# A change to a kernel

A Trainium2 kernel in Tile for eight cores. Each change is traced through the code before it is run; then its result is given, and at the end why.

## The inputs

From the reference program:

~~~python
kernel_name = 'mk_macaron_d1_jaxref_r8_a8f6b9'
_drawn_inputs = setup_float32
def setup_float32(seed: int=0):
    np.random.seed(seed)
    _w = jnp.asarray
    def _L0_attn_setup():
        import jax, jax.numpy as jnp
        import numpy as np
        B, L = (2, 512)
        D_MODEL, D_INNER, D_STATE, D_CONV, DT_RANK = (128, 256, 16, 4, 64)
        EPS = 1e-05
        key = jax.random.key(0)
        ks = jax.random.split(key, 8)
        s = lambda k, shape, scale=0.02: jax.random.normal(k, shape, jnp.float32) * scale
        A_init = jnp.tile(jnp.arange(1, D_STATE + 1, dtype=jnp.float32), (D_INNER, 1))
        return {'x': jax.random.normal(ks[0], (B, L, D_MODEL), jnp.float32), 'W_in': s(ks[1], (D_MODEL, 2 * D_INNER)), 'conv_w': s(ks[2], (D_INNER, D_CONV), 0.2), 'conv_b': jnp.zeros((D_INNER,), jnp.float32), 'W_x': s(ks[3], (D_INNER, DT_RANK + 2 * D_STATE)), 'W_dt': s(ks[4], (DT_RANK, D_INNER), 0.1), 'b_dt': jnp.full((D_INNER,), -4.6, jnp.float32), 'A_log': jnp.log(A_init), 'D_skip': jnp.ones((D_INNER,), jnp.float32), 'W_out': s(ks[5], (D_INNER, D_MODEL)), 'ln_g': jnp.ones((D_MODEL,), jnp.float32), 'ln_b': jnp.zeros((D_MODEL,), jnp.float32)}
    _L0_attn_in = _L0_attn_setup()
    def _L0_ffn_setup():
        import jax, jax.numpy as jnp
        import numpy as np
        B, S, DIM, FFN, E = (4, 256, 128, 512, 8)
        key = jax.random.key(0)
        k0, k1, k2, k3 = jax.random.split(key, 4)
        scale = 0.02
        return {'hidden_states': jax.random.normal(k0, (B, S, DIM), jnp.float32), 'router_w': jax.random.normal(k1, (DIM, E), jnp.float32) * scale, 'router_b': jnp.zeros((E,), jnp.float32), 'w1': jax.random.normal(k2, (E, DIM, 2 * FFN), jnp.float32) * scale, 'w2': jax.random.normal(k3, (E, FFN, DIM), jnp.float32) * scale}
    _L0_ffn_in = _L0_ffn_setup()
    _d = {'L0_attn_x': _L0_attn_in['x'], 'L0_attn_W_in': _L0_attn_in['W_in'], 'L0_attn_conv_w': _L0_attn_in['conv_w'], 'L0_attn_conv_b': _L0_attn_in['conv_b'], 'L0_attn_W_x': _L0_attn_in['W_x'], 'L0_attn_W_dt': _L0_attn_in['W_dt'], 'L0_attn_b_dt': _L0_attn_in['b_dt'], 'L0_attn_A_log': _L0_attn_in['A_log'], 'L0_attn_D_skip': _L0_attn_in['D_skip'], 'L0_attn_W_out': _L0_attn_in['W_out'], 'L0_attn_ln_g': _L0_attn_in['ln_g'], 'L0_attn_ln_b': _L0_attn_in['ln_b'], 'L0_ffn_router_w': _L0_ffn_in['router_w'], 'L0_ffn_router_b': _L0_ffn_in['router_b'], 'L0_ffn_w1': _L0_ffn_in['w1'], 'L0_ffn_w2': _L0_ffn_in['w2']}
    _x0 = _d['L0_attn_x']
    _d['L0_attn_x'] = jax.random.normal(jax.random.fold_in(jax.random.key(0), 1), (2, 1024, 128), dtype=_x0.dtype)
    del _x0
    return _d
def setup_float32(seed=0):
    import zlib
    import numpy as np
    out = dict(_drawn_inputs(seed))
    spreads = {'L0_attn_conv_b': (0.0, 0.1),
     'L0_attn_b_dt': (-4.599999904632568, 0.6),
     'L0_attn_D_skip': (1.0, 0.2),
     'L0_attn_ln_g': (1.0, 0.2),
     'L0_attn_ln_b': (0.0, 0.1),
     'L0_ffn_router_b': (0.0, 0.8)}
    factors = {'L0_attn_W_x': 8.0,
     'L0_attn_W_dt': 8.0,
     'L0_attn_A_log': 8.0,
     'L0_ffn_router_w': 8.0,
     'L0_ffn_w1': 8.0,
     'L0_ffn_w2': 8.0}
    for name, (base, spread) in spreads.items():
        noise = np.random.default_rng([zlib.crc32(name.encode()), seed]).standard_normal(out[name].shape)
        drawn = base * np.exp(spread * noise) if base else spread * noise
        out[name] = jnp.asarray(drawn.astype(out[name].dtype))
    for name, factor in factors.items():
        out[name] = (out[name] * factor).astype(out[name].dtype)
    return out
def setup_inputs():
    return {k: jnp.asarray(v).astype(jnp.bfloat16) for k, v in setup_float32(0).items()}
~~~

## The kernel

This version passes the check below.

~~~python
import concourse.bass as bass
from concourse import mybir
from concourse.libnrt import (
    PhysicalAddress,
    get_dma_mask_from_physical,
    logical_to_physical_core_id,
)
from concourse.kernels.custom_comms.operand import DstId, remote_transfer
F32 = mybir.dt.float32
F16 = mybir.dt.float16
BF = mybir.dt.bfloat16
U32 = mybir.dt.uint32
I32 = mybir.dt.int32
ACTF = mybir.ActivationFunctionType
ALU = mybir.AluOpType
POOL = mybir.EngineType.Pool
PEE = mybir.EngineType.PE
P = 128
T = 256
NE = 8
S = 16
SH = 8
BL = 64
NOV = 3
NB = NE + NOV
SLOTS = NB * BL
NG = NE // 2 + NOV
ENG = 16
MINE = 1024
RM = 12582912.0
ACTE = mybir.EngineType.Activation
DVEE = mybir.EngineType.DVE
def input_shard_spec():
    return {
        "L0_attn_x": ("core_a", ("core_b", "hbm"), None),
        "L0_attn_A_log": (("core_b", "hbm"), None),
        "L0_attn_W_dt": (None, ("core_b", "hbm")),
        "L0_attn_b_dt": (("core_b", "hbm"),),
    }
def phys_of(arm, rank):
    base = arm.logical - arm.logical % 8
    return logical_to_physical_core_id(base + rank, arm.node_id_4, trn_type="TRN2")
def engines(ps, pds, per):
    taken, out = 0, []
    for pd in pds:
        free = get_dma_mask_from_physical(ps, pd) & ~taken
        mine = [e for e in range(ENG) if free >> e & 1][:per]
        assert len(mine) == per
        m = sum(1 << e for e in mine)
        taken |= m
        out.append(m)
    return out
def send(tcc, arm, moves, sem, per):
    ps = arm.pa.phys
    pds = [phys_of(arm, r) for r, _, _ in moves]
    masks = engines(ps, pds, per)
    tr = []
    for (r, src, dst), pd, m in zip(moves, pds, masks):
        pa = PhysicalAddress.from_phys(pd)
        tr.append(
            remote_transfer(
                dst_ids=[DstId(rid=pa.rid, pnc=pa.pnc)],
                dma_engine_mask=m,
                remote_sem=sem.sem,
                src=src,
                dst=dst,
            )
        )
    tcc.remote_dma_fused(tr)
def kernel(tc, ins, outs):
    nc = tc.nc
    with (
        tc.tile_pool(name="sb", bufs=1) as sb,
        tc.tile_pool(name="rot", bufs=3) as rot,
        tc.tile_pool(name="dr", bufs=1, space=bass.MemoryType.DRAM) as dr,
        tc.manual_schedule(engines={ACTE, POOL, PEE, DVEE}),
    ):
        build(tc, nc, ins, outs, sb, rot, dr)
def build(tc, nc, ins, outs, sb, rot, dr):
    V, A, G, PE, SP = nc.vector, nc.scalar, nc.gpsimd, nc.tensor, nc.sync
    full = lambda t: t[tuple(slice(None) for _ in t.shape)]
    g = lambda k: full(ins["L0_attn_" + k])
    r = lambda k: full(ins["L0_ffn_" + k])
    out = full(outs[0])
    def st(name, shape, dt=F16):
        return sb.tile(shape, dt, name=name)
    def psum(name):
        return tc.tile_pool(name=name, bufs=1, space=bass.MemoryType.PSUM)
    def mm(o, l, x, a=True, z=True):
        PE.matmul(o, lhsT=l, rhs=x, start=a, stop=z)
    LNEXP = "natural_log_exp_and_others"
    x_sb = st("x_sb", [P, 2, P], BF)
    SP.dma_start(out=x_sb[:], in_=g("x")[0].rearrange("(p j) d -> p j d", j=2))
    rw = st("rw", [P, NE], BF)
    A.dma_start(out=rw[:], in_=r("router_w"))
    rb = st("rb", [P, NE], BF)
    SP.dma_start(out=rb[:], in_=r("router_b").partition_broadcast(P))
    A.preload_act_table_set(LNEXP)
    w1 = st("w1", [P, NE, 1024], BF)
    w2 = st("w2", [P, NE, 4, P], BF)
    for e in range(0, NE, 2):
        SP.dma_start(out=w1[:, e:e + 2, :], in_=r("w1")[e:e + 2].rearrange("e p f -> p e f"))
    for e in range(0, NE, 2):
        SP.dma_start(out=w2[:, e:e + 2], in_=r("w2")[e:e + 2].rearrange("e (p k) d -> p e k d", k=4))
    w_in = st("w_in", [P, 512], BF)
    SP.dma_start(out=w_in[:], in_=g("W_in"))
    cw = st("cw", [P, 256, 4], BF)
    SP.dma_start(out=cw[:], in_=g("conv_w").partition_broadcast(P))
    w_x = st("w_x", [P, 2, 96], BF)
    SP.dma_start(out=w_x[:], in_=g("W_x").rearrange("(h p) c -> p h c", p=P))
    w_dt = st("w_dt", [64, 2, 64], BF)
    SP.dma_start(out=w_dt[:], in_=g("W_dt").unsqueeze(1).to_broadcast([64, 2, 64]))
    a_log = st("a_log", [P, SH], BF)
    for hf in range(2):
        SP.dma_start(out=a_log[hf * 64:(hf + 1) * 64, :], in_=g("A_log")[:, hf * SH:(hf + 1) * SH])
    w_out = st("w_out", [P, 2, P], BF)
    SP.dma_start(out=w_out[:], in_=g("W_out").rearrange("(h p) c -> p h c", p=P))
    vecs = st("vecs", [2, 3, P], BF)
    for i, k in enumerate(("conv_b", "D_skip")):
        SP.dma_start(out=vecs[:, i, :], in_=g(k).rearrange("(h p) -> h p", p=P))
    for hf in range(2):
        SP.dma_start(out=vecs[0:1, 2, hf * 64:(hf + 1) * 64], in_=g("b_dt").unsqueeze(0))
    ln_g = st("ln_g", [P, P], BF)
    SP.dma_start(out=ln_g[:], in_=g("ln_g").partition_broadcast(P))
    ln_b = st("ln_b", [P, P], BF)
    SP.dma_start(out=ln_b[:], in_=g("ln_b").partition_broadcast(P))
    imprecise = dict(allow_small_or_imprecise_dtypes=True)
    ones16 = st("ones16", [P, P])
    V.memset(ones16[:], 1.0)
    fill = st("fill", [P, 256])
    V.memset(fill[:], 0.0)
    eps = st("eps", [P, 1], F32)
    V.memset(eps[:], 1e-5)
    nrm8 = st("nrm8", [P, NE], F32)
    V.memset(nrm8[:], -RM)
    id16 = st("id16", [P, P])
    G.affine_select(out=id16[:], in_=ones16[:], pattern=[[-1, P]], compare_op=ALU.is_equal,
                    fill=0.0, base=0, channel_multiplier=1)
    dconst = st("dconst", [P, NE], F32)
    G.iota(dconst[:], pattern=[[-BL, NE]], base=NE * BL - BL, channel_multiplier=0, **imprecise)
    V.tensor_scalar(dconst[:], dconst[:], BL * RM, None, ALU.add)
    U16 = st("U16", [P, P])
    G.affine_select(out=U16[:], in_=ones16[:], pattern=[[1, P]], compare_op=ALU.is_gt,
                    fill=0.0, base=0, channel_multiplier=-1)
    G.affine_select(out=U16[:], in_=U16[:], pattern=[[1, P]], compare_op=ALU.not_equal,
                    fill=float(-MINE), base=0, channel_multiplier=-1)
    iota8 = st("iota8", [P, NE], U32)
    G.iota(iota8[:], pattern=[[1, NE]], base=0, channel_multiplier=0)
    e64 = st("e64", [P, 2, NE])
    G.iota(e64[:, 0, :], pattern=[[BL, NE]], base=MINE, channel_multiplier=0, **imprecise)
    G.memset(e64[:, 1, :], -BL / 2)
    G.affine_select(out=e64[:], in_=e64[:], pattern=[[0, 2], [0, NE]], compare_op=ALU.is_equal,
                    fill=0.0, base=0, channel_multiplier=1)
    iotaB = st("iotaB", [P, BL])
    G.iota(iotaB[:], pattern=[[1, BL]], base=-MINE, channel_multiplier=0, **imprecise)
    iotaO = st("iotaO", [P, NOV * BL])
    G.iota(iotaO[:], pattern=[[1, NOV * BL]], base=NE * BL, channel_multiplier=0, **imprecise)
    iota3 = st("iota3", [1, NOV], F32)
    G.iota(iota3[:], pattern=[[1, NOV]], base=0, channel_multiplier=0, **imprecise)
    slotp = st("slotp", [P, NG], F32)
    G.iota(slotp[:, 0:4], pattern=[[P, 4]], base=0, channel_multiplier=1, **imprecise)
    G.iota(slotp[:, 4:NG], pattern=[[BL, NOV]], base=NE * BL, channel_multiplier=1, **imprecise)
    ysb = st("ysb", [P, NG, P])
    V.memset(ysb[:, 4:NG, :], 0.0)
    rcs = st("rcs", [P, 1, NE], F32)
    halo = st("halo", [2, 2, 2, P])
    xcA = st("xcA", [64, 4, T])
    drA = st("drA", [64, 4, T])
    BA = st("BA", [P, 4, 2, S])
    CA = dr.tile([S, 4, T], F16, name="CA")
    Y = st("Y", [P, 2, T])
    fin = st("fin", [P, 8, 2, P], BF)
    V.memset(halo[:], 0.0)
    G.memset(fin[:], 0.0)
    def warm(n, tile_):
        for _ in range(n):
            mm(tile_[:, 0:256], ones16[:], fill[:])
    def rstd(mv, tag, sd=False):
        rs = rot.tile([P, 2, 2], F32, name="rs" + tag)
        A.activation(rs[:, 0, :], mv[:, :, 1], ACTF.Ln, bias=eps[:])
        if sd:
            A.activation(rs[:, 1, :], rs[:, 0, :], ACTF.Exp, scale=0.5)
        A.activation(rs[:, 0, :], rs[:, 0, :], ACTF.Exp, scale=-0.5)
        return rs[:, 0, :], rs[:, 1, :]
    def stats(src, tag, mid=(None, None)):
        sb_ = rot.tile([P, 2, 6], F32, name="st" + tag)
        mv = rot.tile([P, 2, 2], F32, name="mv" + tag)
        for j in range(2):
            V.bn_stats(sb_[:, j, :], src(j))
            if mid[j]:
                mid[j]()
        for j in range(2):
            V.bn_aggr(mv[:, j, :], sb_[:, j, :])
        return mv
    def ffn(*args, **kw):
        with psum("psf") as ps:
            ffn_body(ps, *args, **kw)
    def ffn_body(ps, parts, src, res, dst, tag, xdt, mid=(None, None)):
        def bank():
            return ps.tile([P, 512], F32, name="q" + tag, bufs=6)
        def acc():
            return ps.tile([P, 512], F32, name="acc" + tag, bufs=2)
        first = tag == "1"
        np_ = len(parts)
        xT = rot.tile([P, np_, T], xdt, name="xT" + tag, bufs=1)
        pts = [bank() for _ in parts]
        warm(9 if first else 8, pts[0])
        if first:
            pr = acc()
            mm(pr[:, 0:NE], ones16[:], rw[:])
        mv = stats(src, "f", mid)
        for part, pt in zip(parts, pts):
            for j in range(2):
                mm(pt[:, j * P:(j + 1) * P], part[:, j, :], id16[:])
        for i in range(np_ - 1):
            A.copy(xT[:, i, :], pts[i][:, 0:T])
        rs, sd = rstd(mv, "f", True)
        if first:
            V.tensor_copy(rcs[:, 0, :], pr[:, 0:NE])
        kk = rot.tile([P, 2, NE], F32, name="kk")
        kb = rot.tile([P, 2, NE], F32, name="kb")
        V.tensor_tensor(out=kk[:], in0=rcs[:].to_broadcast([P, 2, NE]), in1=mv[:, :, 0:1].to_broadcast([P, 2, NE]), op=ALU.mult)
        V.tensor_copy(xT[:, np_ - 1, :], pts[-1][:, 0:T])
        V.tensor_tensor(out=kb[:], in0=rb[:].unsqueeze(1).to_broadcast([P, 2, NE]), in1=sd.unsqueeze(2).to_broadcast([P, 2, NE]), op=ALU.mult)
        V.tensor_tensor(out=kk[:], in0=kb[:], in1=kk[:], op=ALU.subtract)
        xn = rot.tile([P, 2, P], F16, name="xn")
        for j in range(2):
            G.tensor_scalar(xn[:, j, :], src(j), mv[:, j, 0:1], rs[:, j:j + 1], ALU.subtract, ALU.mult)
        pl = acc()
        warm(5 if first else 3, pl)
        for j in range(2):
            for i in range(np_):
                mm(pl[:, j * NE:(j + 1) * NE], xT[:, i, j * P:(j + 1) * P], rw[:], i == 0, i == np_ - 1)
        lg = rot.tile([P, 2, NE], F32, name="lg")
        V.tensor_tensor(out=lg[:], in0=pl[:, 0:2 * NE].rearrange("p (j e) -> p j e", j=2), in1=kk[:], op=ALU.add)
        mx = rot.tile([P, 2, 8], F32, name="mx")
        mi = rot.tile([P, 2, 8], U32, name="mi")
        oh = rot.tile([P, 2, NE], F16, name="oh")
        for j in range(2):
            V.max(mx[:, j, :], lg[:, j, :])
        for j in range(2):
            V.max_index(mi[:, j, :], mx[:, j, :], lg[:, j, :])
        nmx = rot.tile([P, 2], F32, name="nmx")
        V.scalar_tensor_tensor(out=nmx[:], in0=mx[:, :, 0], scalar=-1.0, in1=rs, op0=ALU.mult, op1=ALU.mult)
        ex = rot.tile([P, 2, NE], F32, name="ex")
        sm = rot.tile([P, 2], F32, name="sm")
        mp = rot.tile([P, 2], F32, name="mp")
        def weight(j):
            A.activation(ex[:, j, :], lg[:, j, :], ACTF.Exp, bias=nmx[:, j:j + 1], scale=rs[:, j:j + 1], accum_out=sm[:, j:j + 1])
        weight(0)
        V.tensor_tensor(out=oh[:], in0=iota8[:].unsqueeze(1).to_broadcast([P, 2, NE]),
                        in1=mi[:, :, 0:1].to_broadcast([P, 2, NE]), op=ALU.is_equal)
        pr_ = bank()
        pk = acc()
        cs = pr_[:, 0:2 * NE].rearrange("p (j e) -> p j e", j=2)
        cq = pk[:, 2 * NE:4 * NE].rearrange("p (j e) -> p j e", j=2)
        cnt = pk[:, 4 * NE:5 * NE]
        warm(5, pk)
        mm(cs[:, 0, :], U16[:], oh[:, 0, :])
        mm(cs[:, 1, :], ones16[:], oh[:, 0, :], True, False)
        mm(cs[:, 1, :], U16[:], oh[:, 1, :], False, True)
        csS = rot.tile([P, 2, 4], F32, name="csS")
        A.copy(csS[:], cs[:, :, 4:8])
        weight(1)
        A.preload_act_table_set("silu_and_others")
        mm(cnt, ones16[:], e64[:, 1, :], True, False)
        mm(cnt, ones16[:], oh[:, 0, :], False, False)
        mm(cnt, ones16[:], oh[:, 1, :], False, True)
        for j in range(2):
            mm(cq[:, j, :], ones16[:], e64[:, 0, :], True, False)
            if j:
                mm(cq[:, j, :], ones16[:], oh[:, 0, :], False, False)
            mm(cq[:, j, :], U16[:], oh[:, j, :], False, True)
        OH = rot.tile([P, 2, SLOTS], F16, name="OH", bufs=1)
        def pick(j, e0=0, e1=4):
            V.tensor_tensor(out=OH[:, j, e0 * BL:e1 * BL].rearrange("p (e r) -> p e r", r=BL),
                            in0=cs[:, j, e0:e1].unsqueeze(2).to_broadcast([P, e1 - e0, BL]),
                            in1=iotaB[:].unsqueeze(1).to_broadcast([P, e1 - e0, BL]), op=ALU.is_equal)
        for e in range(4, NE - 1):
            for j in range(2):
                G.tensor_scalar(OH[:, j, e * BL:(e + 1) * BL], iotaB[:], csS[:, j, e - 4:e - 3], None, ALU.is_equal)
        def gather(t, lo, hi):
            for j in range(2):
                mm(t[:, 0:hi - lo], xn[:, j, :], OH[:, j, lo:hi], j == 0, j == 1)
        ov = rot.tile([P, NE], F32, name="ov")
        inc = rot.tile([P, NE], F32, name="inc")
        dd = rot.tile([P, NE], F32, name="dd")
        gq = rot.tile([P, 2, NE], F32, name="gq")
        pos = rot.tile([P, 2], F32, name="pos")
        p16 = rot.tile([P, 2], F16, name="p16")
        eq = rot.tile([1, NOV, NE], F32, name="eq")
        ef = rot.tile([1, NOV], F32, name="ef")
        ei = rot.tile([1, NOV], I32, name="ei")
        xs = rot.tile([P, SLOTS], F16, name="xs", bufs=1)
        ga, gb, go = bank(), bank(), bank()
        warm(4, ga)
        pick(0)
        V.tensor_scalar(ov[:], cnt, (1.0 - 1e-3) / BL, RM, ALU.mult, ALU.add)
        pick(1)
        gather(ga, 0, 256)
        warm(2, go)
        V.tensor_tensor_scan(out=inc[:], data0=nrm8[:], data1=ov[:], initial=0.0, op0=ALU.add, op1=ALU.add)
        V.scalar_tensor_tensor(out=dd[:], in0=ov[:], scalar=float(-BL), in1=dconst[:], op0=ALU.mult, op1=ALU.add)
        V.tensor_tensor(out=eq[:], in0=inc[0:1, :].unsqueeze(1).to_broadcast([1, NOV, NE]),
                        in1=iota3[:].unsqueeze(2).to_broadcast([1, NOV, NE]), op=ALU.is_le)
        V.scalar_tensor_tensor(out=dd[:], in0=inc[:], scalar=float(BL), in1=dd[:], op0=ALU.mult, op1=ALU.add)
        V.tensor_copy(xs[:, 0:256], ga[:, 0:256])
        V.scalar_tensor_tensor(out=gq[:], in0=cs, scalar=float(BL - MINE), in1=dd[:].unsqueeze(1).to_broadcast([P, 2, NE]),
                               op0=ALU.is_ge, op1=ALU.mult)
        V.reduce_sum(ef[:], eq[:], axis=mybir.AxisListType.X)
        V.tensor_tensor(out=gq[:], in0=cq, in1=gq[:], op=ALU.add)
        V.tensor_scalar(ei[:], ef[:], float(NE - 1), None, ALU.min)
        V.tensor_tensor(out=gq[:], in0=gq[:], in1=oh[:], op=ALU.mult)
        pick(0, 7, 8)
        V.reduce_sum(pos[:], gq[:], axis=mybir.AxisListType.X)
        pick(1, 7, 8)
        for j in range(2):
            V.tensor_scalar(OH[:, j, 512:], iotaO[:], pos[:, j:j + 1], None, ALU.is_equal)
        OT = rot.tile([P, NG, T], F16, name="OT", bufs=1)
        posb = rot.tile([P, T], F16, name="posb")
        def back():
            ppb = acc()
            for j in range(2):
                mm(ppb[:, j * P:(j + 1) * P], p16[:, j:j + 1].to_broadcast([P, P]), id16[:])
            A.copy(posb[:], ppb[:, 0:T])
            for q in (0, 1, 2, 4, 5):
                G.tensor_scalar(OT[:, q, :], posb[:], slotp[:, q:q + 1], None, ALU.is_equal)
        ev = []
        def w1_of(b, half, k):
            if b < NE:
                w = w1[:, b, half * 512:(half + 1) * 512]
            else:
                w = w1[:, bass.ds(ev[b - NE], 1), half * 512:(half + 1) * 512].rearrange("p a f -> p (a f)")
            return w.rearrange("p (m k) -> p k m", k=4)[:, k, :]
        def w2_of(b, k):
            if b < NE:
                return w2[:, b, k, :]
            return w2[:, bass.ds(ev[b - NE], 1), k, :].rearrange("p a d -> p (a d)")
        hh = rot.tile([P, NB, 4, BL], F16, name="hh", bufs=1)
        def up(step):
            qs = [bank(), bank()]
            n = len(step) * 256
            for half in range(2):
                for i, b in enumerate(step):
                    for k in range(4):
                        c = (4 * i + k) * BL
                        yield lambda c=c, b=b, half=half, k=k: mm(
                            qs[half][:, c:c + BL], w1_of(b, half, k), xs[:, b * BL:(b + 1) * BL])
            def evac():
                sa = rot.tile([P, 512], F16, name="sa")
                A.activation(sa[:, 0:n], qs[0][:, 0:n], ACTF.Silu)
                b0 = step[0]
                V.tensor_tensor(out=hh[:, b0:b0 + len(step)].rearrange("p b k t -> p (b k t)"), in0=qs[1][:, 0:n],
                                in1=sa[:, 0:n], op=ALU.mult)
            yield evac
        def run(gen):
            for f in gen:
                f()
        def mix(main, side, every):
            n = 0
            for f in main:
                f()
                n += 1
                if n % every == 0:
                    f2 = next(side, None)
                    if f2 is not None:
                        f2()
        def chain(*steps):
            for s_ in steps:
                yield from up(s_)
        side = chain((8, 9), (10,))
        run(up((0, 1)))
        A.copy(p16[:], pos[:])
        *s23, e23 = up((2, 3))
        run((f for f in s23))
        gather(gb, 256, 512)
        A.copy(xs[:, 256:512], gb[:, 0:256])
        gather(go, 512, SLOTS)
        V.tensor_copy(xs[:, 512:], go[:, 0:NOV * BL])
        e23()
        back()
        _, vals = nc.values_load_multi_w_load_instructions(
            ei[:], engines=[PEE], min_val=0, max_val=NE - 1,
            skip_runtime_bounds_check_because="clamped to 0..7 above")
        ev.extend(vals)
        mix(up((4, 5)), side, 2)
        mix(up((6, 7)), side, 2)
        run(side)
        for q in (6, 3):
            V.tensor_scalar(OT[:, q, :], posb[:], slotp[:, q:q + 1], None, ALU.is_equal)
        ya, yb, yc, yd_, ye = acc(), bank(), bank(), acc(), bank()
        def down(blocks):
            for b in blocks:
                if b < 4:
                    o = ya[BL * (b % 2):BL * (b % 2) + BL, b // 2 * P:b // 2 * P + P]
                elif b < NE:
                    o = (yb if b < 6 else yc)[BL * (b % 2):BL * (b % 2) + BL, 0:P]
                elif b < NE + 2:
                    o = yd_[0:BL, (b - NE) * P:(b - NE + 1) * P]
                else:
                    o = ye[0:BL, 0:P]
                for k in range(4):
                    yield lambda b=b, k=k, o=o: mm(o, hh[:, b, k, :], w2_of(b, k), k == 0, k == 3)
        run(down((0, 1, 2, 3)))
        A.copy(ysb[:, 0:2, :].rearrange("p a b -> p (a b)"), ya[:, 0:256])
        side = down((8, 9, 10))
        mix(down((4, 5, 6, 7)), side, 1)
        run(side)
        A.copy(ysb[:, 2, :], yb[:, 0:P])
        V.reciprocal(mp[:], sm[:])
        V.tensor_scalar(mp[:], mp[:], 0.5, None, ALU.mult)
        V.tensor_copy(ysb[0:BL, 4:6, :].rearrange("p a b -> p (a b)"), yd_[0:BL, 0:2 * P])
        A.copy(ysb[0:BL, 6, :], ye[0:BL, 0:P])
        A.preload_act_table_set(LNEXP)
        V.tensor_copy(ysb[:, 3, :], yc[:, 0:P])
        py = [bank(), bank()]
        order = (0, 1, 2, 4, 5, 6, 3)
        for j in range(2):
            for q in order:
                mm(py[j][:, 0:P], OT[:, q, j * P:(j + 1) * P], ysb[:, q, :], q == order[0], q == order[-1])
        for j in range(2):
            V.scalar_tensor_tensor(out=dst(j), in0=py[j][:, 0:P], scalar=mp[:, j:j + 1], in1=res(j),
                                   op0=ALU.mult, op1=ALU.add)
    def mixer(ps):
        def bb():
            return ps.tile([P, 1024], F32, name="bb", bufs=3)
        def acc():
            return ps.tile([P, 512], F32, name="acc", bufs=2)
        pv = acc()
        for i in range(2):
            mm(pv[:, 2 * i:2 * i + 2], vecs[:, i, :], id16[0:2, 0:2])
        mm(pv[:, 4:5], vecs[0:1, 2, :], id16[0:1, 0:1])
        cols = st("cols", [P, 5], F32)
        Wk = st("Wk", [P, 4, 256])
        for k in (3, 2, 1, 0):
            G.tensor_tensor(out=Wk[:, k, :], in0=w_in[:, 0:256], in1=cw[:, :, k], op=ALU.mult)
        I2 = st("I2", [P, 64])
        G.tensor_tensor(out=I2[:], in0=id16[:, 0:64], in1=id16[:, 64:128], op=ALU.add)
        Aneg = st("Aneg", [P, SH], F32)
        xn2 = st("xn2", [P, 2, P])
        mvb = stats(lambda j: x1[:, j, :], "b")
        V.tensor_copy(cols[:], pv[:, 0:5])
        rsb, _ = rstd(mvb, "b")
        A.activation(Aneg[:], a_log[:], ACTF.Exp)
        A.preload_act_table_set("silu_and_others")
        for j in (1, 0):
            V.tensor_scalar(xn2[:, j, :], x1[:, j, :], mvb[:, j, 0:1], rsb[:, j:j + 1], ALU.subtract, ALU.mult)
        for arm in tc.SwitchCoreId([POOL], n=256):
            rank = arm.logical % 8
            slot = 0 if (rank % 4) != 3 else 1
            send(tcc, arm, [((rank & 4) + ((rank + 1) & 3), xn2[P - 2:P, :, :], halo[:, slot, :, :])], s_halo, 8)
        G.tensor_scalar(Aneg[:], Aneg[:], -1.0, None, ALU.mult)
        tcc.wait_inc(s_halo, 8, acquire=[halo[:]])
        x1b = st("x1b", [P, 2, P], F32)
        for j in range(2):
            G.tensor_tensor(out=x1b[:, j, :], in0=x1[:, j, :], in1=ln_b[:], op=ALU.add)
        pt = bb()
        warm(8, pt)
        for j in (1, 0):
            mm(pt[:, j:T:2], xn2[:, j, :], id16[:])
        xT = st("xT", [P, T])
        V.tensor_copy(xT[:], pt[:, 0:T])
        pc = bb()
        warm(2, pc)
        hT = st("hT", [P, 4])
        ph = acc()
        def conv(h):
            for k in (3, 2, 1, 0):
                sft = 3 - k
                mm(pc[:, h * 512 + sft:h * 512 + T], Wk[:, k, h * P:(h + 1) * P], xT[:, 0:T - sft], k == 3, False)
        def edge(h):
            for k in range(3):
                mm(pc[:, h * 512:h * 512 + 3 - k], Wk[:, k, h * P:(h + 1) * P], hT[:, k + 1:4], False, k == 2)
        conv(0)
        for j in range(2):
            mm(ph[:, j:4:2], halo[:, 0, j, :], id16[0:2, 0:2])
        V.tensor_copy(hT[:], ph[:, 0:4])
        conv(1)
        edge(0)
        edge(1)
        pz = bb()
        for h in range(2):
            mm(pz[:, h * T:(h + 1) * T], w_in[:, 256 + h * P:256 + (h + 1) * P], xT[:])
        xc = st("xc", [P, 2, T])
        sz = st("sz", [P, 2, T])
        for h in range(2):
            A.activation(xc[:, h, :], pc[:, h * 512:h * 512 + T], ACTF.Silu, bias=cols[:, h:h + 1])
        for arm in tc.SwitchCoreId([POOL], n=256):
            rank = arm.logical % 8
            q, die = rank % 4, rank & 4
            send(tcc, arm, [(die + p, xc[(p % 2) * 64:(p % 2) * 64 + 64, p // 2, :], xcA[:, q, :]) for p in range(4)], s_xc, 4)
        A.activation(sz[:].rearrange("p a b -> p (a b)"), pz[:, 0:512], ACTF.Silu)
        A.preload_act_table_set("softplus")
        pd = acc()
        warm(3, pd)
        for h in range(2):
            mm(pd[0:96, 0:T], w_x[:, h, :], xc[:, h, :], h == 0, h == 1)
        dbl = st("dbl", [96, T])
        V.tensor_copy(dbl[:], pd[0:96, 0:T])
        pB = acc()
        for j in range(2):
            for h in range(2):
                mm(pB[:, j * S:(j + 1) * S], xc[:, h, j * P:(j + 1) * P], w_x[:, h, 64:80], h == 0, h == 1)
        BT = st("BT", [P, 2, S])
        V.tensor_copy(BT[:].rearrange("p a b -> p (a b)"), pB[:, 0:2 * S])
        for arm in tc.SwitchCoreId([POOL], n=256):
            rank = arm.logical % 8
            q, die = rank % 4, rank & 4
            send(tcc, arm, [(die + p, dbl[0:64, :], drA[:, q, :]) for p in range(4)], s_dr, 4)
            send(tcc, arm, [(die + p, BT[:].rearrange("p j c -> p (j c)"), BA[:, q].rearrange("p j c -> p (j c)"))
                            for p in range(4)], s_b, 4)
            send(tcc, arm, [(die + p, dbl[80:96, :], CA[:, q, :]) for p in range(4)], s_c, 4)
        tcc.wait_inc(s_dr, 16, acquire=[drA[:]])
        tcc.wait_inc(s_b, 16, acquire=[BA[:]])
        tcc.wait_inc(s_xc, 16, acquire=[xcA[:]])
        yd = st("yd", [P, 2, T])
        for h in range(2):
            V.scalar_tensor_tensor(out=yd[:, h, :], in0=xc[:, h, :], scalar=cols[:, 2 + h:3 + h], in1=sz[:, h, :],
                                   op0=ALU.mult, op1=ALU.mult)
        B8 = BA[:].rearrange("p q j c -> p (q j) c")
        NBD = 6
        Bds = [st(f"Bd{sl}", [P, 8, 2, P]) for sl in range(NBD)]
        BUs = {sl: st(f"BU{sl}", [P, 8, 2, 64]) for sl in range(NBD, SH)}
        B32 = st("B32", [P, 8, 2, SH - NBD], F32)
        def make_bd(sl, c):
            G.affine_select(out=Bds[sl][:, 4 * c:4 * c + 4],
                            in_=B8[:, 4 * c:4 * c + 4, sl:sl + SH + 1:SH].unsqueeze(3).to_broadcast([P, 4, 2, P]),
                            pattern=[[0, 4], [0, 2], [-1, P]], compare_op=ALU.is_equal, fill=0.0, base=0,
                            channel_multiplier=1)
        make_bd(0, 0)
        tcc.wait_inc(s_c, 16, acquire=[CA[:]])
        make_bd(0, 1)
        G.tensor_copy(B32[:], B8.rearrange("p i (hf s) -> p i hf s", hf=2)[:, :, :, NBD:])
        for sl in range(1, NBD):
            make_bd(sl, 0)
            make_bd(sl, 1)
        xcf = xcA[:].rearrange("p q t -> p (q t)")
        drf = drA[:].rearrange("p q t -> p (q t)")
        dtf = st("dt", [P, 4 * T], F32)
        u = st("u", [64, 4 * T])
        U8 = st("U8", [P, 8, 64])
        pdt = [acc(), acc()]
        warm(10, pdt[0])
        half = [slice(0, 512), slice(512, 1024)]
        for c in range(2):
            mm(pdt[c][:], w_dt[:].rearrange("p a b -> p (a b)"), drf[:, half[c]])
        pu = bb()
        for c in range(2):
            A.activation(dtf[:, half[c]], pdt[c][:], ACTF.Softplus, bias=cols[:, 4:5])
        warm(8, pu)
        A.preload_act_table_set(LNEXP)
        for c in range(2):
            V.tensor_tensor(out=u[:, half[c]], in0=dtf[0:64, half[c]], in1=xcf[:, half[c]], op=ALU.mult)
        pbs, dAs, hss, hCs = {}, {}, {}, {}
        todo = [(sl, i, hf) for sl in range(NBD, SH) for i in range(8) for hf in range(2)]
        def scale_u(n):
            for sl, i, hf in todo[:n]:
                A.activation(BUs[sl][:, i, hf, :], U8[:, i, :], ACTF.Copy, scale=B32[:, i, hf, sl - NBD:sl - NBD + 1])
            del todo[:n]
        def feed(sl):
            pbs[sl] = bb()
            if sl >= NBD:
                warm(7, pbs[sl])
                for i in range(8):
                    mm(pbs[sl][:, i * P:(i + 1) * P], BUs[sl][:, i].rearrange("p a b -> p (a b)"), id16[:])
                return
            for i in range(8):
                for hf in range(2):
                    mm(pbs[sl][hf * 64:(hf + 1) * 64, i * P:(i + 1) * P], U8[:, i, :], Bds[sl][:, i, hf, :])
        def decay(sl, a=0, z=1024):
            if sl not in dAs:
                dAs[sl] = rot.tile([P, 4 * T], F16, name="dA")
            A.activation(dAs[sl][:, a:z], dtf[:, a:z], ACTF.Exp, scale=Aneg[:, sl:sl + 1])
        pb0 = [acc(), acc()]
        for c in range(2):
            for i in range(4 * c, 4 * c + 4):
                mm(pu[:, c * 512 + (i % 4) * 64:c * 512 + (i % 4 + 1) * 64], u[:, i * P:(i + 1) * P], id16[0:64, 0:64])
            decay(0, 512 * c, 512 * c + 512)
            V.tensor_copy(U8[:, 4 * c:4 * c + 4].rearrange("p a b -> p (a b)"), pu[:, c * 512:c * 512 + 256])
            if c == 0:
                warm(2, pb0[0])
            for i in range(4 * c, 4 * c + 4):
                for hf in range(2):
                    mm(pb0[c][hf * 64:(hf + 1) * 64, (i % 4) * P:(i % 4 + 1) * P], U8[:, i, :], Bds[0][:, i, hf, :])
        Cb = st("Cb", [P, SH, 4 * T])
        for sl in range(SH):
            for hf in range(2):
                SP.dma_start(out=Cb[hf * 64:(hf + 1) * 64, sl, :],
                             in_=CA[sl + SH * hf, :, :].rearrange("q t -> (q t)").partition_broadcast(64))
        ys = st("ys", [64, 4, T])
        on_pool = (1, 2, 3, 4, 5)
        LAST = SH - 1
        def scan(sl, a, z):
            if a == 0:
                hss[sl] = rot.tile([P, 4 * T], F16, name="hs", bufs=7)
                hCs[sl] = rot.tile([P, 4 * T], F16, name="hC", bufs=7)
            V.tensor_tensor_scan(out=hss[sl][:, a:z], data0=dAs[sl][:, a:z], data1=pbs[sl][:, a:z] if sl else pb0[a // 512][:],
                                 initial=0.0 if a == 0 else hss[sl][:, a - 1:a], op0=ALU.mult, op1=ALU.add)
        def times_c(sl, a, z):
            (G if sl in on_pool else V).tensor_tensor(out=hCs[sl][:, a:z], in0=hss[sl][:, a:z], in1=Cb[:, sl, a:z], op=ALU.mult)
        def ysum(sl):
            cuts = [(0, 512), (512, 1024)] if sl < LAST else [(0, 512), (512, 768), (768, 1024)]
            for a, z in cuts:
                c = a // 512
                mm(yacc[c][0:64, a - 512 * c:z - 512 * c], I2[:], hCs[sl][:, a:z], sl == 0, sl == LAST and z % 512 == 0)
        for sl in range(1, 3):
            feed(sl)
            decay(sl)
        yacc = [acc(), acc()]
        scan(0, 0, 512)
        scan(0, 512, 1024)
        scale_u(2)
        feed(3)
        decay(3)
        scale_u(5)
        scan(1, 0, 1024)
        times_c(0, 0, 1024)
        ysum(0)
        feed(4)
        decay(4)
        scale_u(5)
        scan(2, 0, 1024)
        times_c(1, 0, 1024)
        feed(5)
        decay(5)
        scale_u(5)
        scan(3, 0, 1024)
        times_c(2, 0, 1024)
        ysum(1)
        feed(6)
        decay(6)
        scale_u(15)
        scan(4, 0, 1024)
        times_c(3, 0, 1024)
        ysum(2)
        feed(7)
        decay(7)
        scan(5, 0, 1024)
        times_c(4, 0, 1024)
        ysum(3)
        scan(6, 0, 1024)
        times_c(5, 0, 1024)
        ysum(4)
        spare = bb()
        warm(7, spare)
        ysum(5)
        scan(7, 0, 768)
        times_c(6, 0, 1024)
        ysum(6)
        times_c(7, 0, 768)
        scan(7, 768, 1024)
        times_c(7, 768, 1024)
        ysum(7)
        A.copy(ys[:, 0:2, :].rearrange("p a b -> p (a b)"), yacc[0][0:64, :])
        V.tensor_copy(ys[:, 2:4, :].rearrange("p a b -> p (a b)"), yacc[1][0:64, :])
        for arm in tc.SwitchCoreId([POOL], n=256):
            rank = arm.logical % 8
            q, die = rank % 4, rank & 4
            send(tcc, arm, [(die + p, ys[:, p, :], Y[(q % 2) * 64:(q % 2) * 64 + 64, q // 2, :]) for p in range(4)], s_y, 4)
        tcc.wait_inc(s_y, 16, acquire=[Y[:]])
        yg = st("yg", [P, 2, T])
        po = bb()
        warm(7, po)
        for j in range(2):
            for h in range(2):
                mm(po[:, j * 512:j * 512 + P], yd[:, h, j:T:2], w_out[:, h, :], h == 0, False)
        for h in range(2):
            V.tensor_tensor(out=yg[:, h, :], in0=Y[:, h, :], in1=sz[:, h, :], op=ALU.mult)
        for h in range(2):
            for j in range(2):
                mm(po[:, j * 512:j * 512 + P], yg[:, h, j:T:2], w_out[:, h, :], False, h == 1)
        mvc = stats(lambda j: po[:, j * 512:j * 512 + P], "c")
        rsc, _ = rstd(mvc, "c")
        an = st("an", [P, 2, P], F32)
        for j in range(2):
            V.scalar_tensor_tensor(out=an[:, j, :], in0=po[:, j * 512:j * 512 + P], scalar=mvc[:, j, 0:1], in1=ln_g[:],
                                   op0=ALU.subtract, op1=ALU.mult)
        for j in range(2):
            V.scalar_tensor_tensor(out=x2[:, j, :], in0=an[:, j, :], scalar=rsc[:, j:j + 1], in1=x1b[:, j, :],
                                   op0=ALU.mult, op1=ALU.add)
            A.copy(xhi[:, j, :], x2[:, j, :])
    def split(j):
        V.tensor_tensor(out=xlo[:, j, :], in0=x2[:, j, :], in1=xhi[:, j, :], op=ALU.subtract)
    x1 = st("x1", [P, 2, P], F32)
    x2 = st("x2", [P, 2, P], F32)
    xhi = st("xhi", [P, 2, P], BF)
    xlo = st("xlo", [P, 2, P])
    with tc.collective(replica_groups=[list(range(8))], sems=8,
                       shared_outs=[halo[:], xcA[:], drA[:], BA[:], CA[:], Y[:], fin[:]]) as tcc:
        s_halo, s_xc, s_dr, s_b, s_c, s_y, s_near, s_far = tcc.sems
        ffn([x_sb], lambda j: x_sb[:, j, :], lambda j: x_sb[:, j, :], lambda j: x1[:, j, :], "1", BF)
        with psum("psm") as ps:
            mixer(ps)
        x3 = st("x3", [P, 2, P], BF)
        ffn([xhi, xlo], lambda j: x2[:, j, :], lambda j: x2[:, j, :], lambda j: x3[:, j, :], "2", F16,
            mid=(lambda: split(0), lambda: split(1)))
        for arm in tc.SwitchCoreId([POOL], n=256):
            rank = arm.logical % 8
            if rank:
                for j in range(2):
                    send(tcc, arm, [(0, x3[:, j, :], fin[:, rank, j, :])], s_near if rank < 4 else s_far, 8)
            else:
                tcc.wait_inc(s_near, 3 * 16, acquire=[fin[:, 1:4]])
                tcc.wait_inc(s_far, 4 * 16, acquire=[fin[:, 4:8]])
        of = out.rearrange("b (c p j) d -> p (b c) (j d)", c=4, p=P)
        SP.dma_start(out=of[:, 0], in_=x3[:].rearrange("p j d -> p (j d)"))
        A.dma_start(out=of[:, 1:4], in_=fin[:, 1:4].rearrange("p q j d -> p q (j d)"))
        SP.dma_start(out=of[:, 4:8], in_=fin[:, 4:8].rearrange("p q j d -> p q (j d)"))
~~~

## The check

Each version is built for the chip and then run in the instruction-level simulator with its race detector on. The run must end, and the outputs must be finite and agree with the reference within bounds. A version can fail by a data race, a semaphore race, a deadlock, NaN or inf, wrong values, a read of memory that it has not written, or a refusal by the build. The simulator fills memory that was never written with NaN and refuses most reads of bytes that still belong to an earlier tile. Tile gives a tile its slot at its first write; tiles of one tag take their slots in the order in which the code first writes them, while other ready work may be reordered; a deadlock over slots is found when the kernel is built.

## Change 1, to the kernel above

~~~diff
--- before.py
+++ after.py
@@ -50,7 +50,7 @@
         taken |= m
         out.append(m)
     return out
-def send(tcc, arm, moves, sem, per):
+def send(tcc, arm, moves, sem, per, local=None):
     ps = arm.pa.phys
     pds = [phys_of(arm, r) for r, _, _ in moves]
     masks = engines(ps, pds, per)
@@ -66,7 +66,7 @@
                 dst=dst,
             )
         )
-    tcc.remote_dma_fused(tr)
+    tcc.remote_dma_fused(tr, local_sem=local)
 def kernel(tc, ins, outs):
     nc = tc.nc
     with (
@@ -171,7 +171,9 @@
     Y = st("Y", [P, 2, T])
     fin = st("fin", [P, 8, 2, P], BF)
     V.memset(halo[:], 0.0)
-    G.memset(fin[:], 0.0)
+    V.memset(fin[:, 0:5], 0.0)
+    A.copy(fin[:, 5:8].rearrange("p q j d -> p (q j d)").bitcast(F32),
+           fill[:, 0:2].bitcast(F32).to_broadcast([P, 3 * P]))
     def warm(n, tile_):
         for _ in range(n):
             mm(tile_[:, 0:256], ones16[:], fill[:])
@@ -227,7 +229,7 @@
         for j in range(2):
             G.tensor_scalar(xn[:, j, :], src(j), mv[:, j, 0:1], rs[:, j:j + 1], ALU.subtract, ALU.mult)
         pl = acc()
-        warm(5 if first else 3, pl)
+        warm(3, pl)
         for j in range(2):
             for i in range(np_):
                 mm(pl[:, j * NE:(j + 1) * NE], xT[:, i, j * P:(j + 1) * P], rw[:], i == 0, i == np_ - 1)
@@ -255,7 +257,7 @@
         cs = pr_[:, 0:2 * NE].rearrange("p (j e) -> p j e", j=2)
         cq = pk[:, 2 * NE:4 * NE].rearrange("p (j e) -> p j e", j=2)
         cnt = pk[:, 4 * NE:5 * NE]
-        warm(5, pk)
+        warm(7 if first else 5, pk)
         mm(cs[:, 0, :], U16[:], oh[:, 0, :])
         mm(cs[:, 1, :], ones16[:], oh[:, 0, :], True, False)
         mm(cs[:, 1, :], U16[:], oh[:, 1, :], False, True)
@@ -485,10 +487,6 @@
         sz = st("sz", [P, 2, T])
         for h in range(2):
             A.activation(xc[:, h, :], pc[:, h * 512:h * 512 + T], ACTF.Silu, bias=cols[:, h:h + 1])
-        for arm in tc.SwitchCoreId([POOL], n=256):
-            rank = arm.logical % 8
-            q, die = rank % 4, rank & 4
-            send(tcc, arm, [(die + p, xc[(p % 2) * 64:(p % 2) * 64 + 64, p // 2, :], xcA[:, q, :]) for p in range(4)], s_xc, 4)
         A.activation(sz[:].rearrange("p a b -> p (a b)"), pz[:, 0:512], ACTF.Silu)
         A.preload_act_table_set("softplus")
         pd = acc()
@@ -506,10 +504,13 @@
         for arm in tc.SwitchCoreId([POOL], n=256):
             rank = arm.logical % 8
             q, die = rank % 4, rank & 4
+            send(tcc, arm, [(die + p, xc[(p % 2) * 64:(p % 2) * 64 + 64, p // 2, :], xcA[:, q, :]) for p in range(4)],
+                 s_xc, 4, s_own)
             send(tcc, arm, [(die + p, dbl[0:64, :], drA[:, q, :]) for p in range(4)], s_dr, 4)
             send(tcc, arm, [(die + p, BT[:].rearrange("p j c -> p (j c)"), BA[:, q].rearrange("p j c -> p (j c)"))
                             for p in range(4)], s_b, 4)
             send(tcc, arm, [(die + p, dbl[80:96, :], CA[:, q, :]) for p in range(4)], s_c, 4)
+            tcc.wait_inc(s_own, 16, acquire_for_writing=[xc[:]])
         tcc.wait_inc(s_dr, 16, acquire=[drA[:]])
         tcc.wait_inc(s_b, 16, acquire=[BA[:]])
         tcc.wait_inc(s_xc, 16, acquire=[xcA[:]])
@@ -544,10 +545,10 @@
         half = [slice(0, 512), slice(512, 1024)]
         for c in range(2):
             mm(pdt[c][:], w_dt[:].rearrange("p a b -> p (a b)"), drf[:, half[c]])
-        pu = bb()
+        pu = [bb(), bb()]
         for c in range(2):
             A.activation(dtf[:, half[c]], pdt[c][:], ACTF.Softplus, bias=cols[:, 4:5])
-        warm(8, pu)
+        warm(8, pu[0])
         A.preload_act_table_set(LNEXP)
         for c in range(2):
             V.tensor_tensor(out=u[:, half[c]], in0=dtf[0:64, half[c]], in1=xcf[:, half[c]], op=ALU.mult)
@@ -573,10 +574,11 @@
             A.activation(dAs[sl][:, a:z], dtf[:, a:z], ACTF.Exp, scale=Aneg[:, sl:sl + 1])
         pb0 = [acc(), acc()]
         for c in range(2):
-            for i in range(4 * c, 4 * c + 4):
-                mm(pu[:, c * 512 + (i % 4) * 64:c * 512 + (i % 4 + 1) * 64], u[:, i * P:(i + 1) * P], id16[0:64, 0:64])
+            for i in range(4):
+                mm(pu[c][:, i * 64:(i + 1) * 64], u[:, (4 * c + i) * P:(4 * c + i + 1) * P], id16[0:64, 0:64])
+        for c in range(2):
             decay(0, 512 * c, 512 * c + 512)
-            V.tensor_copy(U8[:, 4 * c:4 * c + 4].rearrange("p a b -> p (a b)"), pu[:, c * 512:c * 512 + 256])
+            V.tensor_copy(U8[:, 4 * c:4 * c + 4].rearrange("p a b -> p (a b)"), pu[c][:, 0:256])
             if c == 0:
                 warm(2, pb0[0])
             for i in range(4 * c, 4 * c + 4):
@@ -685,9 +687,9 @@
     x2 = st("x2", [P, 2, P], F32)
     xhi = st("xhi", [P, 2, P], BF)
     xlo = st("xlo", [P, 2, P])
-    with tc.collective(replica_groups=[list(range(8))], sems=8,
+    with tc.collective(replica_groups=[list(range(8))], sems=9,
                        shared_outs=[halo[:], xcA[:], drA[:], BA[:], CA[:], Y[:], fin[:]]) as tcc:
-        s_halo, s_xc, s_dr, s_b, s_c, s_y, s_near, s_far = tcc.sems
+        s_halo, s_xc, s_dr, s_b, s_c, s_y, s_near, s_far, s_own = tcc.sems
         ffn([x_sb], lambda j: x_sb[:, j, :], lambda j: x_sb[:, j, :], lambda j: x1[:, j, :], "1", BF)
         with psum("psm") as ps:
             mixer(ps)
~~~

### Trace

1. Hunks in order.
- `send` gains `local=None` and passes `local_sem=local` to `tcc.remote_dma_fused`.
- The zeroing of `fin` moves from Pool to `V.memset(fin[:, 0:5])` plus an `A.copy` into `fin[:, 5:8]` that reads `fill`.
- `warm` on `pl` becomes 3 for both FFNs.
- `warm` on `pk` becomes 7 in the first FFN.
- The `s_xc` send leaves its own switch.
- It reappears at the head of the next switch with `s_own`, and `tcc.wait_inc(s_own, 16, acquire_for_writing=[xc[:]])` ends each arm.
- `pu` becomes two tiles of tag `bb`, and the warm goes to `pu[0]`.
- All eight `pu` matmuls now precede the decay/copy/`pb0` loop.
- `sems` goes from 8 to 9, and `s_own` is unpacked last.

2. `send` default. The halo, dr, b, c, y and final sends omit the argument and get `local_sem=None`. Whether that equals the method's own default is not printed. Only the xc send passes a semaphore object. `remote_sem=sem.sem` unwraps, while `local_sem` gets the collective's object. The two go to different callees, and the signature of `remote_dma_fused` is left out.

3. `fin` shapes. The tile is `[P, 8, 2, P]` bf16, so each q holds 256 elements or 512 bytes. The memset covers q 0 to 4. The copy covers q 5, 6, 7: 768 bf16, which is 1536 bytes or 384 fp32, and `3 * P` is 384. The output begins 2560 bytes into the row, a multiple of 4. The input `fill[:, 0:2]` is two fp16, 4 bytes, one fp32 per partition, broadcast to 384. The shapes agree, and together the two writes cover all eight q without overlap.

4. Is the source written, and is the value right? `V.memset(fill[:], 0.0)` stands earlier and covers 256 columns. Two fp16 zeros form fp32 0.0, and writing it gives two bf16 zeros. ScalarE may read and write SBUF. The Trainium skill's ScalarE page says cheap functions such as copy appear in every table set, so the loaded LNEXP set serves. The write order from DVE to ACT is a tracked dependency on `fill`. Closed.

5. Could a remote write to `fin` meet the new local zeroing? Both local writers precede `with tc.collective(... shared_outs=[... fin[:]])`, as the Pool memset did. Peers write `fin` only in the last switch, after waits on halo and exchange semaphores. What the collective emits on entry is not printed, but `fin` is named in its `shared_outs`, and `halo` and `ysb` show DVE already used for setup. No new unordered pair follows from the printed lines.

6. Warm counts. `warm(3, pl)` writes `pl[:, 0:256]` with start and stop set. The logits use columns 0 to 15, the first matmul of each j having start. Two fewer warms leave no read column unwritten: the read is `pl[:, 0:2 * NE]`, all written by the logits. The seven warms on `pk` precede `cnt` and `cq` on the same in-order PE queue, and both open with start True. Only timing changes.

7. The moved xc send. It reads `xc[(p % 2) * 64: +64, p // 2, :]`, written by the two Silu activations with h = 0 and 1. p = 0 takes partitions 0 to 63 of h 0; p = 1 takes 64 to 127 of h 0; p = 3 takes 64 to 127 of h 1. The destination is `xcA[:, q, :]`, `[64, T]`. All operands are as before. Does any wait now precede its send? The first wait after the old place was `tcc.wait_inc(s_dr, 16 ...)`, which still follows all four sends. `s_xc` still gets four senders times 4 engines, 16. No cyclic wait appears between cores.

8. `s_own`. One send uses it, once per core: four moves with `per` 4, sixteen engine shares. The existing counts give the unit: halo has one sender with 8 engines and waits 8; `s_near` has three ranks with two sends of 8 and waits 48. At one increment per engine, the local total is 4 × 4 = 16. Had the local side followed the ordinary DMA rule of a single completion of 16, the total would again be 16. No other increment can meet this wait, so no semaphore race is visible. Exact local semantics are not printed.

9. Can the Pool wait hang? Before it, Pool has issued all four sends, so peers are not starved. The xc transfer needs only `xc` and peer memory; `dbl` and `BT` come from PE, DVE and ACT work that does not depend on the later Pool queue. Each core takes one arm. If the builder added counts over arms, the wait would be too high. This remains an unseen builder property, not a printed fault.

10. `acquire_for_writing=[xc[:]]`. Later uses of `xc` are reads, by `yd` on DVE. The annotation can at most make that read wait on Pool, and nothing in Pool's wait depends on `yd`. The tile is allocated once with `bufs=1`, so no slot is reused. Scope: `s_own` is bound in `build` before `mixer(ps)` runs, so the closure resolves.

11. `bb` slots. Each is 4096 bytes, two banks; three make 6 banks, and `acc` adds 2, total 8, unchanged. First writes run `pt`, `pc`, `pz`, `pu[0]`, `pu[1]`, then feeds 1 to 7, `spare`, `po`. `pu[0]` follows the release of `pt` by the `xT` copy; `pu[1]` that of `pc` by the xc activations; feed 1 that of `pz` by the `sz` activation. Feed 2 follows `pu[0]`'s U8 copy, feed 3 `pu[1]`'s. Feed 4 needs scan 1, written before it; feed 5 scan 2; feed 6 scan 3; feed 7 scan 4; `spare` scan 5; `po` scan 6. Each releasing reader precedes its successor in code. No slot cycle.

12. The split loop. For c = 0 the matmuls read `u` columns 0 to 511, for c = 1 512 to 1023: `(4 * 1 + 3) * P` is 896, ending at 1024. Outputs are `pu[c]` columns 0 to 255, four blocks of 64, all read by the U8 copy. Each block is one start/stop matmul, so clearing bits loses no partial sum. PE then waits on U8 c = 0 for `pb0[0]`; DVE makes that copy from finished `pu[0]`. ACT has no PE dependency for `decay`. `pb0` takes the `pdt` slots after Softplus. Closed. Separate tiles also keep the DVE read of `pu[0]` away from the banks of `pu[1]`, as the skill's PSUM collision rule wants.

13. Weighing. No certain fault appears. The riskiest access is the xc transfer under an explicit local semaphore; `tcc.wait_inc(s_own, 16, ...)` closes it with 4 × 4 increments, and nothing rewrites `xc` afterwards. The remaining doubt is how the unseen collective counts that wait across arms; a hang would be the form. The forecast is a pass.

Verdict before the run: it passes the check (chance of passing: 77 in 100).

### Result

The version passed the check.

## Why change 1 passed

A near version read memory that it had not written, or went out of bounds:

~~~text
concourse.bass_interp.WorkerFailure: Worker process crashed during simulation: 2 (exit code 1), 3 (exit code 1), 4 (exit code 1), 5 (exit code 1), 6 (exit code 1), 7 (exit code 1), 8 (exit code 1)
Worker 2 raised RuntimeError: Attempt to read data for sbuf tensor fin_185 (id: 40) accessed memory that's uninitialized
(The other workers' errors are in this exception's `raised`, and on stderr.)
~~~

From that version to this one (the hunks that bear on the fault; 7 others are left out):

~~~diff
--- before.py
+++ after.py
@@ -172,4 +172,7 @@
     fin = st("fin", [P, 8, 2, P], BF)
     V.memset(halo[:], 0.0)
+    V.memset(fin[:, 0:5], 0.0)
+    A.copy(fin[:, 5:8].rearrange("p q j d -> p (q j d)").bitcast(F32),
+           fill[:, 0:2].bitcast(F32).to_broadcast([P, 3 * P]))
     def warm(n, tile_):
         for _ in range(n):
~~~

The weakest place is `fin`. Every core ends with `A.dma_start(out=of[:, 1:4], in_=fin[:, 1:4]...)` and `SP.dma_start(out=of[:, 4:8], in_=fin[:, 4:8]...)`. Only rank 0 receives into `fin`: the others send to core 0 under `if rank:`. On seven cores, local code must therefore write q 1 to 7 first.

The change drops `G.memset(fin[:], 0.0)`, but `V.memset(fin[:, 0:5], 0.0)` writes q 0 to 4. The `A.copy` writes q 5 to 7: 3 × 256 bf16, or 384 fp32, against `3 * P`. Its source `fill` was zeroed before.

The near version has none of these writes to `fin`. Its message names `fin_185` as uninitialized and lists crashes in workers 2 to 8 but not 1. These are likely ranks 1 to 7, failing at the final DMAs; the message does not name the instruction. The deciding rule, that in the simulator a DMA may not read unwritten SBUF bytes, fits the message.

The new `s_own` also holds: four moves on four engines give 16, and `xc` is never rewritten. The `wait_inc` only declares that count, which is met by the kernel's end.

On a chip. No chip run of this version is shown, and a pass in the simulator leaves that open.

The trace in hindsight. The forecast was right. Step 3 decided it: the two writes "cover all eight q"; it did not name the final DMAs on ranks 1 to 7 as the readers at risk.

Step 10 is false: "The annotation can at most make that read wait on Pool". By default `wait_inc` executes nothing on Pool, and `acquire_for_writing` delays later writes only, so `yd` does not wait. Step 9 is false in "Can the Pool wait hang? Before it, Pool has issued all four sends": no Pool wait exists. Its doubt about arms closes too: each announces 16, and the largest, 16, counts.

Steps 2, 5 and 8 rested on left-out lines: the signature, the collective's entry and the local semaphore's unit. The pass settles the build and the count of 16 in the simulator.

To carry over. When one full memset of a receive buffer is split or moved, add up the slices written locally and compare them with what every core reads at the end, including the cores to which nobody sends.
